# A change to a kernel

A Trainium2 kernel in raw Bass. Each change is traced through the code before it is run; then its result is given, and at the end why.

## The inputs

From the reference program:

~~~python
kernel_name = 'mk_gnn_resnorm_d4_gnn_r64_0a89d3'
~~~

The reference program's inputs, by name, type and shape:

~~~text
x: float32 [100000, 48]
src: int32 [25000]
dst: int32 [25000]
edge_attr_40: float32 [25000, 40]
edge_attr_48: float32 [25000, 48]
edge_weight: float32 [25000]
node_type_119: int32 [100000]
node_vec: float32 [100000]
L0_gnn_eps: float32 [1]
L1_gnn_W: float32 [48, 48]
L1_gnn_b: float32 [48]
L2_gnn_W: float32 [48, 48]
L2_gnn_b: float32 [48]
L3_gnn_W1: float32 [48, 40]
L3_gnn_b1: float32 [48]
L3_gnn_W2: float32 [48, 48]
L3_gnn_b2: float32 [48]
L3_gnn_emb: float32 [119, 32]
L3_gnn_adaptW: float32 [32, 32]
L3_gnn_gamma: float32 [48]
L3_gnn_beta: float32 [48]
~~~

## The kernel

This version passes the check below. Parts that the changes do not touch are left out, as marked.

~~~python
from contextlib import ExitStack, contextmanager
import concourse.bass as bass
from concourse import mybir
P = 128
D = 48
N = 100000
CN = 784
NP = P * CN
E = 25000
CE = 196
EP = P * CE
R = 28
H = 14
NBLK = CE // R
DBLK = CN // R
PER = DBLK // NBLK
XW = 52
RW = 98
A_DIM = 40
Z = 120
G = 32
EPS = 1e-5
SORT_C = 256
SORT_P = EP // SORT_C
SKIP = float(1 << 20)
HALF_NODES = NP // 2
F32 = mybir.dt.float32
I32 = mybir.dt.int32
# ... lines 29 to 31 left out
    def __init__(self, sem, step=1):
        self.sem, self.step, self.n, self.turn = sem, step, 0, 0
    def add(self):
        self.n += self.step
        return self.step
    def up(self, times=1):
        self.n += self.step * times
        return self.now()
    def now(self):
        return self.turn + self.n
def sort_turns():
    now, turns = 0, []
    for m in range(1, 16):
        if m > 8:
            turns.append(now)
            now = (now + 1 + m - 8) % 2
            turns.append(now)
            now = (now + 1) % 2
        now = (now + min(m, 8)) % 2
    return turns, now
@contextmanager
def loop(eng, times, per):
    with eng.Fori(0, times) as i:
        before = {c: c.n for c in per}
        for c, k in per.items():
            c.turn = i * (k * c.step)
        yield i
        for c, k in per.items():
            assert c.n - before[c] == k * c.step, (c.sem, c.n - before[c], k * c.step)
            c.turn = 0
    for c, k in per.items():
        c.n = before[c] + times * k * c.step
def bass_gnn(nc, A, OUT):
    ALU, ACT, X = mybir.AluOpType, mybir.ActivationFunctionType, mybir.AxisListType.X
    ctx = ExitStack()
    with ctx:
        def sb(name, shape, dt=F32):
            return ctx.enter_context(nc.sbuf_tensor(name, shape, dt))
# ... lines 70 to 82 left out
        SRT = dram("sorted_src", [P * SORT_C + 2], I32)
        def blk(table, k, w=D):
            return table.rearrange("(p c) d -> p c d", p=P)[:, bass.ds(k * R, R), 0:w]
        MG = sb("MG", [P, 1 + CE, D])
        M = MG[:, 1:1 + CE, :]
        XS = sb("XS", [P, CE, D])
        GX = sb("GX", [P, CE, D + 2])
        ring = sb("ring", [P, 2, H, RW])
        idx = sb("idx", [P, 2, H], I32)
        sumb = sb("sumb", [P, 2, D * (H + 1)])
        din = sb("din", [P, 2, R * XW])
        du = sb("du", [P, 2, R, D])
        sq = sb("sq", [P, 2, R, D])
# ... lines 96 to 102 left out
        c2s = sb("c2s", [P, 1])
        srs = sb("srs", [P, 2, R])
        deg = sb("deg", [P, CN])
        srcI = sb("srcI", [P, CE], I32)
        dstI = sb("dstI", [P, CE], I32)
        dstS = sb("dstS", [P, CE], I32)
        key = sb("key", [P, CE])
        keyn = sb("keyn", [P, CE])
        cont = sb("cont", [P, CE])
# ... lines 112 to 114 left out
        cnt = sb("cnt", [P, CE])
        put = sb("put", [P, CE], I32)
        zs = sb("zs", [P, CE])
        zd = sb("zd", [P, CE])
        nv = sb("nv", [P, CE])
        dg = sb("dg", [P, CE])
        t0 = sb("t0", [P, CE])
# ... lines 122 to 124 left out
        ident = sb("ident", [P, P])
        identb = sb("identb", [P, P], BF16)
# ... lines 127 to 130 left out
        w2b = sb("w2b", [97, 96])
# ... lines 132 to 139 stand in the diff
        psgn = sb("psgn", [P, 8])
        va = sb("va", [P, SORT_C])
        vb = sb("vb", [P, SORT_C])
        zero1 = sb("zero1", [P, 1])
# ... lines 144 to 147 left out
        gflat = GX[:, :, :].rearrange("p c w -> p (c w)")
# ... lines 149 to 154 left out
        embT = gflat[0:G, 6000:6000 + Z]
        adT = gflat[0:G, 6200:6200 + G]
        dy = gflat[:, 3000:3000 + 2 * R * D].rearrange("p (h c d) -> p h c d", h=2, d=D)
        ohs = du[:, :, :, :].rearrange("p h c d -> p (h c d)")[:, 0:R * Z // 2].bitcast(BF16).rearrange(
            "p (c z) -> p c z", z=Z)
        ohd = sq[:, :, :, :].rearrange("p h c d -> p (h c d)")[:, 0:R * Z // 2].bitcast(BF16).rearrange(
# ... lines 161 to 178 stand in the diff
        psA, psB, psC, psG = ps("psA"), ps("psB"), ps("psC"), ps("psG")
        psO = [ps("psO0"), ps("psO1"), psA, psB]
        S = {n: sem(n) for n in (
# ... lines 182 to 185 left out
            "centered", "squared", "var_ready", "std_ready",
            "fill0", "fill1", "ring_free", "kept", "scanned", "xs_free", "sc0", "sc1", "stage_free",
            "rows_ready", "rows_new", "idx_ready", "s_done",
            "h_ready", "trans", "hT_ready", "mm", "mm_used", "ask_act", "act_done", "ask_pe", "pe_done",
            "mlp_ld", "mlp_free", "hots", "mlp_t", "mlp_a", "mlp_o", "mlp_g", "mlp_used",
            "rec_ready", "rec_st", "srt_ready", "srt_st", "srt_ld")}
        FROM_DMA = ("consts", "edges", "ea48", "xa_ld0", "xa_ld1", "ld0", "ld1", "st0", "st1",
                    "fill0", "fill1", "sc0", "sc1", "mlp_ld", "rec_st", "srt_st", "srt_ld")
        def views(*names):
            return [Count(S[n], 16 if n in FROM_DMA else 1) for n in names]
        block = ctx.enter_context(nc.Block())
        @block.sync
        def _(sp):
            consts, edges, ea48 = views("consts", "edges", "ea48")
            for to, of in ((srcI[:, :], A["src"][1:EP + 1]), (dstI[:, :], A["dst"][1:EP + 1]),
                           (t0[:, :].bitcast(I32), A["dst"][2:EP + 2]), (cnt[:, :].bitcast(I32), A["dst"][0:EP]),
                           (ew, A["ew"])):
                sp.dma_start(to, of.rearrange("(p c) -> p c", p=P)).then_inc(edges.sem, edges.add())
# ... lines 204 to 210 stand in the diff
            sp.dma_start(c2e[:, :], A["eps"].broadcast_to([P, 1])).then_inc(consts.sem, consts.add())
            sp.dma_start(M, A["ea48"].rearrange("(p c) d -> p c d", p=P)).then_inc(ea48.sem, ea48.add())
            ld, st = views("ld0", "ld1"), views("st0", "st1")
            xld = views("xa_ld0", "xa_ld1")
# ... lines 215 to 222 left out
            with loop(sp, DBLK // 2 - 1, {xld[0]: 1, xld[1]: 1, st[0]: 1, st[1]: 1, col_ready: 2}) as i:
                for h in range(2):
                    xa_store(h, 2 * i + h)
                for h in range(2):
                    sp.wait_ge(st[h].sem, st[h].now())
                    xa_load(h, 2 * i + 2 + h)
            for h in range(2):
                xa_store(h, DBLK - 2 + h)
# ... lines 231 to 236 stand in the diff
                sp.dma_start(din[:, h, 0:R * w], blk(table, k, w).rearrange("p c d -> p (c d)")).then_inc(ld[h].sem, ld[h].add())
            def store(h, k, tables):
                sp.wait_ge(out_ready.sem, out_ready.up())
                for buf, table in tables:
                    sp.dma_start(blk(table, k), buf[:, h, :, :]).then_inc(st[h].sem, st[h].add())
            def dense(table, w, tables, before=None):
# ... lines 243 to 254 left out
                for h in range(2):
                    sp.wait_ge(st[h].sem, st[h].now())
                sp.sem_inc(S["short_done"], 1)
# ... lines 258 to 279 stand in the diff
                sp.wait_ge(s_done.sem, s_done.up(2))
            dense(X2, D, [(do, X3), (do, X3C)], scattered)
            dense(X3C, D, [(do, OUT)])
            sp.wait_ge(s_done.sem, s_done.up(2))
        @block.gpsimd
        def _(pool):
# ... lines 286 to 333 left out
            scatter(X2)
# ... lines 335 to 342 stand in the diff
            scatter(OUT)
        @block.scalar
        def _(act):
# ... lines 346 to 375 left out
            def take(h, uses):
                act.wait_ge(fill[h].sem, fill[h].up(H))
                for to, of in uses:
                    nc.scalar.activation(to, of, ACT.Copy).then_inc(own.sem, own.add())
                act.wait_ge(own.sem, own.now())
                act.sem_inc(S["ring_free"], 1)
                act.sem_inc(S["kept"], 1)
# ... lines 383 to 391 left out
            def norm(units, scale=1.0 / D):
                squares(units)
                roots(units, scale)
# ... lines 395 to 406 left out
            def function(of, what=ACT.Sqrt):
# ... lines 408 to 431 stand in the diff
                for q in range(PER // 2):
# ... lines 433 to 441 left out
            with loop(act, NBLK - 1, {stage_free: 2, rows_new: 1, centered: PER, var_ready: PER, trans: 4 * PER}) as i:
# ... lines 443 to 466 stand in the diff
                give_back(2 * i + 1, 1)
# ... lines 468 to 505 left out
        def _(pe):
# ... lines 507 to 517 left out
            def product(blocks, weights):
# ... lines 519 to 529 left out
                for k in range(4 * len(blocks)):
# ... lines 531 to 533 left out
                    for j in range(2 if g == 3 else 4):
                        last = T.matmul(psO[g][:, j * 96:(j + 1) * 96], hT[0:97, g % 2, j * P:(j + 1) * P],
                                        weights[:, :], start=True, stop=True)
# ... lines 537 to 543 stand in the diff
            def count_edges(g, start, stop):
                pe.wait_ge(hot.sem, hot.up())
                for c in range(2):
                    last = T.matmul((psA, psB)[c][:, 0:CN // 2], ohp[:, g, :],
                                    ohc[:, g, c * (CN // 2):(c + 1) * (CN // 2)],
                                    start=start, stop=stop, skip_group_check=True)
                last.then_inc(S["counted"], 1)
            for g in range(4):
                count_edges(g, g == 0, False)
            with loop(pe, CE // 4 - 2, {hot: 4}) as i:
                for g in range(4):
# ... lines 555 to 560 stand in the diff
                ld[h].n = 16 * DBLK // 2
            with loop(pe, NBLK, {ld[0]: PER // 2, ld[1]: PER // 2, hT_ready: 4 * PER, mm_used: 4 * PER}) as i:
# ... lines 563 to 597 stand in the diff
                    last.then_inc(S["mlp_g"], 1)
# ... lines 599 to 604 left out
                    product([(su_rows, None)], weights)
# ... lines 606 to 616 stand in the diff
            products(w2b)
# ... lines 618 to 620 left out
        def _(dve):
            V = nc.vector
            own, = views("dve")
            def one(instruction):
                instruction.then_inc(own.sem, own.add())
                dve.wait_ge(own.sem, own.now())
            def along(t, w=D):
                return t.unsqueeze(2).broadcast_to([P, t.shape[1], w])
# ... lines 629 to 635 left out
            def ask_act():
                dve.sem_inc(S["ask_act"], 1)
                dve.wait_ge(act_done.sem, act_done.up())
            def ask_pe():
                dve.sem_inc(S["ask_pe"], 1)
                dve.wait_ge(pe_done.sem, pe_done.up())
# ... lines 642 to 646 left out
            dve.wait_ge(S["consts"], 16 * 17)
            one(V.tensor_scalar(c2e[:, :], c2e[:, :], 2.0, None, ALU.add))
            one(V.tensor_scalar(rows[:, 0, :], rows[:, 0, :], 0.0, None, ALU.max))
            dve.sem_inc(S["init"], 1)
# ... lines 651 to 657 stand in the diff
                one(V.tensor_copy(to[:, :], psG[0:D + 1, 0:P]))
            def order(key, after, before):
                V.tensor_tensor(end[:, :], key, after, ALU.not_equal).then_inc(own.sem, own.add())
                one(V.tensor_tensor(cont[:, :], key, before, ALU.is_equal))
                V.tensor_scalar(carry[:, 0:1], end[:, CE - 1:CE], -1.0, 1.0, ALU.mult, ALU.add).then_inc(own.sem, own.add())
                one(V.tensor_scalar(pre[:, :], key, key[:, 0:1], cont[:, 0:1], ALU.is_equal, ALU.mult))
                one(V.tensor_scalar(suf[:, :], key, key[:, CE - 1:CE], carry[:, 0:1], ALU.is_equal, ALU.mult))
                flipped(fullT, pre[:, CE - 1:CE])
# ... lines 666 to 669 left out
                dve.sem_inc(S["idx_ready"], 1)
# ... lines 671 to 694 left out
                                    ).then_inc(S["hot"], 1)
# ... lines 696 to 701 stand in the diff
            def scan(h):
                part = slice(h * D * (H + 1), (h + 1) * D * (H + 1))
                return V.tensor_tensor_scan(sums_row[:, part], mask_row, terms_row[:, part], 0.0, ALU.mult, ALU.add)
# ... lines 705 to 717 stand in the diff
                                ).then_inc(own.sem, own.add())
# ... lines 719 to 721 left out
                one(V.tensor_scalar(terms[:, 0, :, 1:H + 1], terms[:, 0, :, 1:H + 1], 0.0, None, ALU.max))
# ... lines 723 to 728 stand in the diff
            def counts(of):
                one(V.tensor_tensor_scan(cnt[:, :], cont[:, :], of, 0.0, ALU.mult, ALU.add))
            def carries(with_counts):
                V.memset(shT[:, 0:1], 0.0).then_inc(own.sem, own.add())
                V.tensor_copy(tail[:, 0:D], M[:, CE - 1, :]).then_inc(own.sem, own.add())
# ... lines 734 to 744 left out
            def norm(units, factor=None, free=False, stores=False, keep=None):
                for h, x, u, out in units:
                    V.tensor_reduce(mu[:, h, :], x, X, ALU.add).then_inc(own.sem, own.add())
                dve.wait_ge(own.sem, own.now())
                for h, x, u, out in units:
                    V.scalar_tensor_tensor(u, along(mu[:, h, :]), -1.0 / D, x, ALU.mult, ALU.add
                                           ).then_inc(S["centered"], 1)
                for h, x, u, out in units:
                    dve.wait_ge(squared.sem, squared.up())
                    if free:
                        dve.sem_inc(S["in_free"], 1)
                    V.tensor_reduce(var[:, h, :], sq[:, h, :, :], X, ALU.add).then_inc(S["var_ready"], 1)
                for h, x, u, out in units:
                    dve.wait_ge(std_ready.sem, std_ready.up())
                    V.reciprocal(srs[:, h, :], std[:, h, :]).then_inc(own.sem, own.add())
                    if keep:
                        V.tensor_copy(keep(h), var[:, h, :]).then_inc(own.sem, own.add())
                dve.wait_ge(own.sem, own.now())
                for h, x, u, out in units:
                    if stores:
                        dve.wait_ge(st[h].sem, st[h].now())
                    if factor is None:
                        V.tensor_tensor(out, u, along(srs[:, h, :]), ALU.mult).then_inc(own.sem, own.add())
                    else:
                        V.scalar_tensor_tensor(out, u, factor, along(srs[:, h, :]), ALU.mult, ALU.mult
                                               ).then_inc(own.sem, own.add())
                dve.wait_ge(own.sem, own.now())
            NORM1, NORM2 = 3, 6
            DU = [du[:, h, :, :] for h in range(2)]
            DO = [do[:, h, :, :] for h in range(2)]
# ... lines 775 to 777 left out
            one(V.memset(t0[:, :], 1.0))
# ... lines 779 to 787 stand in the diff
                    norm([(h, wide(h, XW), DU[h], DO[h]) for h in range(2)], factor=c2e[:, 0:1], free=True, stores=True)
                    for h in range(2):
# ... lines 790 to 804 stand in the diff
# ... lines 805 to 824 left out
            V.tensor_copy(zbd, zd[:, :]).then_inc(own.sem, own.add())
# ... lines 826 to 829 left out
# ... lines 830 to 839 stand in the diff
                dve.sem_inc(S["hots"], 1)
                for g in range(R // 4):
# ... lines 842 to 864 stand in the diff
            ask_act()
# ... lines 866 to 868 left out
            def update_by_product():
                with loop(dve, NBLK, {own: 2 + 1 + NORM1, mm: 4, mm_used: 4, squared: 1, std_ready: 1}) as i:
# ... lines 871 to 876 left out
# ... lines 877 to 882 stand in the diff
                V.tensor_tensor_scan(M[:, ::-1, f], t0[:, ::-1], M[:, ::-1, f], 0.0, ALU.mult, ALU.add).then_inc(own.sem, own.add())
# ... lines 884 to 891 left out
            with loop(dve, NBLK, {own: 3}) as i:
                cols = bass.ds(i * R, R)
# ... lines 894 to 956 stand in the diff
            with loop(dve, NBLK, {own: 2 * (4 + NORM2), ld[0]: 2, ld[1]: 2, st[0]: 4, st[1]: 4,
# ... lines 958 to 1032 left out
def kernel(**inputs):
# ... lines 1034 to 1039 left out
    def padded(a, rows, width):
        out = np.zeros((rows, width), a.dtype)
        out[:a.shape[0], :a.shape[1]] = a
        return out
# ... lines 1044 to 1057 left out
    psgn = np.ones((P, 8), f32)
    psgn[:, 0] = 1 - 2 * (place & 1)
    for m in range(9, 16):
        now = (place >> (m - 8)) & 1 if m < 15 else 0
        psgn[:, m - 8] = (1 - 2 * now) * (1 - 2 * ((place >> (m - 9)) & 1))
# ... lines 1063 to 1069 stand in the diff
        "ident": np.eye(P, dtype=f32), "identb": np.eye(P).astype(ml_dtypes.bfloat16),
# ... lines 1071 to 1077 stand in the diff
        "eps": f["L0_gnn_eps"][None],
# ... lines 1079 to 1086 left out
~~~

## The check

Each version is built for the chip and then run in the instruction-level simulator with its race detector on. The run must end, and the outputs must be finite and agree with the reference within bounds. A version can fail by a data race, a semaphore race, a deadlock, NaN or inf, wrong values, a read of memory that it has not written, or a refusal by the build. The simulator fills memory that was never written with NaN and refuses most reads of bytes that still belong to an earlier tile.

## Change 1, to the kernel above

~~~diff
--- before.py
+++ after.py
@@ -132,8 +132,7 @@
         wm1 = sb("wm1", [A_DIM, D])
         bm1 = sb("bm1", [D, 1])
         wm2 = sb("wm2", [D + 1, D])
-        embw = sb("embw", [Z, G])
-        eaw = sb("eaw", [Z, G])
+        logit = sb("logit", [Z, 3, Z], BF16)
         rows = sb("rows", [P, 3, D])
         c2e = sb("c2e", [P, 1])
         lneps = sb("lneps", [P, 1])
@@ -161,18 +160,19 @@
             "p (c z) -> p c z", z=Z)
         zbs = du[:, :, :, :].rearrange("p h c d -> p (h c d)")[:, 1700:1700 + CE // 2].bitcast(BF16)
         zbd = du[:, :, :, :].rearrange("p h c d -> p (h c d)")[:, 1800:1800 + CE // 2].bitcast(BF16)
-        pos = din[:, 1, 0:SORT_C].bitcast(I32)
-        ea = din[:, 0, 0:R * A_DIM].rearrange("p (c a) -> p c a", a=A_DIM)
+        pos = gflat[:, 7000:7000 + SORT_C].bitcast(I32)
+        aez = gflat[0:G, 6800:6800 + Z]
+        pair_f = gflat[0:Z, 6400:6400 + Z]
+        part_f = gflat[0:Z, 6600:6600 + Z]
+        dflat = din[:, :, :].rearrange("p h w -> p (h w)")
+        eaT = [dflat[0:A_DIM, k * 512:(k + 1) * 512] for k in (0, 1, 2, 3, 0, 1, 2)]
         doflat = do[:, :, :, :].rearrange("p h c d -> p (h c d)")
-        eaT = doflat[0:A_DIM, 0:512]
         h1T = doflat[0:D + 1, 512:1024]
-        zT = doflat[0:Z, 1024:2048]
-        ejs = [doflat[:, 2048 + 128 * k:2048 + 128 * k + 4 * G].rearrange("p (c g) -> p c g", g=G) for k in range(2)]
-        prod = sq[:, 1, R - 4:R, 0:G]
+        zT = doflat[0:Z, 0:256].bitcast(BF16)
+        prod = sq[:, :, :, :].rearrange("p h c d -> p (h c d)")[:, 1700:1700 + 4 * Z].rearrange("p (c z) -> p c z", z=Z)
         gsum = doflat[:, 2400:2400 + 4 * D].rearrange("p (c d) -> p c d", d=D)
         lg = sb("lg", [P, 4])
         iotaz = sb("iotaz", [P, Z], BF16)
-        cib = sb("cib", [P, R])
         restT = sb("restT", [D + 1, P])
         ew = t1[:, :]
         psT = [ps("psT0"), ps("psT1")]
@@ -204,7 +204,7 @@
             sp.dma_start(vb[0:SORT_P, :].bitcast(I32), A["src"][1:EP + 1].rearrange("(p c) -> p c", p=SORT_P)).then_inc(edges.sem, edges.add())
             for to, name in ((iota, "iota"), (iotaz[:], "iotaz"), (ident[:], "ident"), (identb[:], "identb"),
                              (w1b[:], "w1b"), (w2b[:], "w2b"), (wm1[:], "wm1"), (bm1[:], "bm1"), (wm2[:], "wm2"),
-                             (embw[:], "emb"), (embT, "embT"), (adT, "adT"), (psgn[:], "psgn")):
+                             (embT, "embT"), (adT, "adT"), (psgn[:], "psgn"), (pos, "pos")):
                 sp.dma_start(to, A[name]).then_inc(consts.sem, consts.add())
             for j, name in enumerate(("b2", "gamma", "beta")):
                 sp.dma_start(rows[:, j, :], A[name].broadcast_to([P, D])).then_inc(consts.sem, consts.add())
@@ -231,6 +231,11 @@
             for h in range(2):
                 sp.wait_ge(st[h].sem, st[h].now())
             sp.sem_inc(S["xa_done"], 1)
+            srt_ready, srt_st, srt_ld = views("srt_ready", "srt_st", "srt_ld")
+            sp.wait_ge(srt_ready.sem, srt_ready.up())
+            sp.dma_start(SRT[1:P * SORT_C + 1].rearrange("(p c) -> p c", p=P), vb[:, :].bitcast(I32)).then_inc(srt_st.sem, srt_st.add())
+            sp.dma_start(SRT[0:1].rearrange("(p c) -> p c", p=1), zero1[0:1, 0:1].bitcast(I32)).then_inc(srt_st.sem, srt_st.add())
+            sp.wait_ge(srt_st.sem, srt_st.now())
             in_free, out_ready = views("in_free", "out_ready")
             def load(h, k, table, w):
                 sp.wait_ge(in_free.sem, in_free.up())
@@ -258,22 +263,19 @@
             dense(A["xaux"], XW, [(do, X1), (dy, Y1)])
             dense(X1, D, [(do, X2)])
             mld, mfree = views("mlp_ld", "mlp_free")
-            with loop(sp, NBLK, {mld: 1, mfree: 1}) as i:
-                sp.wait_ge(mfree.sem, mfree.up())
-                sp.dma_start(ea, A["ea40"].rearrange("(p c) a -> p c a", p=P)[:, bass.ds(i * R, R), :]).then_inc(mld.sem, mld.add())
-            sp.dma_start(pos, A["pos"]).then_inc(consts.sem, consts.add())
+            with loop(sp, NBLK, {mld: R // 4, mfree: R // 4}) as i:
+                for g in range(R // 4):
+                    sp.wait_ge(mfree.sem, mfree.up())
+                    sp.dma_start(eaT[g], A["ea40T"][:, bass.ds(i * (R // 4) + g, 1), :].rearrange("a g w -> a (g w)")
+                                 ).then_inc(mld.sem, mld.add())
             rec_ready, rec_st = views("rec_ready", "rec_st")
             recv = REC.rearrange("(p c) w -> p c w", p=P)
             sp.wait_ge(rec_ready.sem, rec_ready.up())
             sp.dma_start(recv[:, :, D:RW], GX[:, :, :]).then_inc(rec_st.sem, rec_st.add())
             sp.wait_ge(rec_ready.sem, rec_ready.up())
             sp.dma_start(recv[:, :, 0:D], M).then_inc(rec_st.sem, rec_st.add())
-            srt_ready, srt_st, srt_ld = views("srt_ready", "srt_st", "srt_ld")
             sp.wait_ge(srt_ready.sem, srt_ready.up())
-            sp.dma_start(SRT[1:P * SORT_C + 1].rearrange("(p c) -> p c", p=P), vb[:, :].bitcast(I32)).then_inc(srt_st.sem, srt_st.add())
-            sp.dma_start(SRT[0:1].rearrange("(p c) -> p c", p=1), zero1[0:1, 0:1].bitcast(I32)).then_inc(srt_st.sem, srt_st.add())
-            sp.wait_ge(srt_st.sem, srt_st.now())
-            for at, to in ((1, t0), (2, keyn), (0, cont)):
+            for at, to in ((1, zs), (2, zd), (0, cnt)):
                 sp.dma_start(to[:, :].bitcast(I32), SRT[at:at + EP].rearrange("(p c) -> p c", p=P)).then_inc(srt_ld.sem, srt_ld.add())
             s_done, = views("s_done")
             def scattered():
@@ -335,8 +337,10 @@
             pool.wait_ge(idx_ready.sem, idx_ready.up())
             gather(X2, D, srcI)
             pool.wait_ge(rec_st.sem, rec_st.up(2))
+            pool.wait_ge(idx_ready.sem, idx_ready.up())
             gather(REC, RW, dstI)
             pool.wait_ge(short_done.sem, short_done.up())
+            pool.wait_ge(idx_ready.sem, idx_ready.up())
             scatter(X3)
             gather(X3, D, dstS)
             pool.wait_ge(short_done.sem, short_done.up())
@@ -408,24 +412,40 @@
                 act.wait_ge(ask.sem, ask.up())
                 nc.scalar.activation(of, of, what).then_inc(S["act_done"], 1)
             pair = [(0, du[:, 0, :, :]), (1, du[:, 1, :, :])]
-            with loop(act, NBLK, {own: 4, fill[0]: H, fill[1]: H}) as i:
-                for h in range(2):
-                    cols = bass.ds((2 * i + h) * H, H)
-                    take(h, [(XS[:, cols, :], ring[:, h, :, 0:D]),
-                             (zs[:, cols], ring[:, h, :, D + 1].bitcast(I32))])
+            xld = views("xa_ld0", "xa_ld1")
+            def source_rows(c, h):
+                cols = bass.ds(c * H, H)
+                take(h, [(XS[:, cols, :], ring[:, h, :, 0:D]),
+                         (zs[:, cols], ring[:, h, :, D + 1].bitcast(I32))])
+            def degrees(k):
+                for h in range(2):
+                    act.wait_ge(xld[h].sem, xld[h].up())
+                    nc.scalar.activation(din[:, h, :].rearrange("p (c w) -> p c w", w=XW)[:, :, D + 3],
+                                         deg[:, bass.ds((k + h) * R, R)], ACT.Copy).then_inc(S["col_ready"], 1)
+            with loop(act, 3, {own: 4, fill[0]: H, fill[1]: H}) as i:
+                for h in range(2):
+                    source_rows(2 * i + h, h)
+            act.wait_ge(S["deg_done"], 1)
+            with loop(act, 3, {own: 4, fill[0]: H, fill[1]: H, xld[0]: 4, xld[1]: 4}) as i:
+                for h in range(2):
+                    degrees(8 * i + 4 * h)
+                    degrees(8 * i + 4 * h + 2)
+                    source_rows(2 * i + 6 + h, h)
+            for h in range(2):
+                degrees(24 + 2 * h)
+                source_rows(12 + h, h)
             function(deg[:, :])
-            with loop(act, NBLK, {own: 8, fill[0]: H, fill[1]: H, xs_free: 2, centered: PER + 1,
-                                  var_ready: PER + 1, ask: 1}) as i:
-                act.wait_ge(xs_free.sem, xs_free.up(2))
-                for h in range(2):
+            with loop(act, NBLK, {own: 8, fill[0]: H, fill[1]: H, xs_free: 2, centered: PER, var_ready: PER}) as i:
+                for h in range(2):
+                    norm(pair, c2s[:, 0:1])
+                    act.wait_ge(xs_free.sem, xs_free.up())
                     cols = bass.ds((2 * i + h) * H, H)
                     take(h, [(XS[:, cols, :], ring[:, h, :, 0:D]),
                              (nv[:, cols], ring[:, h, :, D]),
                              (zd[:, cols], ring[:, h, :, D + 1].bitcast(I32)),
                              (dg[:, cols], ring[:, h, :, D + 3])])
-                for _ in range(PER // 2):
-                    norm(pair, c2s[:, 0:1])
-                function(cib[:, :])
+            function(t0[:, :])
+            with loop(act, NBLK, {centered: 1, var_ready: 1}) as i:
                 norm([(0, su[:, :, :])])
             def short1(i, last=False):
                 to_stage(M, i)
@@ -443,24 +463,20 @@
                 short1(i)
             short1(NBLK - 1, True)
             function(t1[:, :], ACT.Sin)
-            mt, mo = views("mlp_t", "mlp_o")
-            with loop(act, NBLK, {mt: 3 * R // 4, mo: R // 4, fill[0]: H, fill[1]: H, spread: 6, scanned: 2,
-                                  returned: 2}) as i:
+            mt, = views("mlp_t")
+            mfree = S["mlp_free"]
+            with loop(act, NBLK, {mt: 2 * R // 4, fill[0]: H, fill[1]: H, spread: 6, scanned: 2, returned: 2}) as i:
+                def one_hots():
+                    act.wait_ge(mt.sem, mt.up())
+                    nc.scalar.activation(zT, psO[0][0:Z, 0:256].bitcast(BF16), ACT.Copy).then_inc(S["mlp_a"], 1)
                 take_terms(2 * i, 0)
-                def operands():
+                one_hots()
+                for g in range(R // 4):
                     act.wait_ge(mt.sem, mt.up())
-                    nc.scalar.activation(zT, psO[0][0:Z, :].bitcast(BF16), ACT.Copy).then_inc(S["mlp_a"], 1)
-                    act.wait_ge(mt.sem, mt.up())
-                    nc.scalar.activation(eaT, psT[0][0:A_DIM, :], ACT.Copy).then_inc(S["mlp_a"], 1)
-                operands()
-                for g in range(R // 4):
-                    act.wait_ge(mo.sem, mo.up())
-                    nc.scalar.activation(ejs[g % 2], (psB, psC)[g % 2][:, 4 * G:8 * G].rearrange("p (c g) -> p c g", g=G),
-                                         ACT.Copy).then_inc(S["mlp_a"], 1)
-                    act.wait_ge(mt.sem, mt.up())
+                    act.sem_inc(mfree, 1)
                     nc.scalar.activation(h1T[0:D, :], psA[0:D, :], ACT.Silu, bias=bm1[:, 0:1]).then_inc(S["mlp_a"], 1)
                     if g + 1 < R // 4:
-                        operands()
+                        one_hots()
                     if g == 2:
                         give_back(2 * i, 0)
                         take_terms(2 * i + 1, 1)
@@ -537,7 +553,9 @@
                     last.then_inc(S["mm"], 1)
                     if k + 2 < 4 * len(blocks):
                         turn(k + 2)
-            T.matmul(psG[0:Z, 0:G], embT[:, :], adT[:, :], start=True, stop=True).then_inc(S["pe_done"], 1)
+            T.matmul(psG[0:G, 0:Z], adT, embT, start=True, stop=True).then_inc(S["pe_done"], 1)
+            pe.wait_ge(ask.sem, ask.up())
+            T.matmul(psG[0:Z, 0:Z], embT, aez, start=True, stop=True).then_inc(S["pe_done"], 1)
             flip()
             flip()
             pe.sem_inc(S["counted"], 4)
@@ -555,6 +573,11 @@
                     count_edges(g, False, False)
             for g in range(4):
                 count_edges(g, False, g == 3)
+            for n in sort_turns()[0]:
+                pe.wait_ge(ask.sem, ask.up())
+                for h in range(2):
+                    last = T.transpose(psT[0][:, h * P:(h + 1) * P], (vb, va)[n][:, h * P:(h + 1) * P], ident[:, :])
+                last.then_inc(S["pe_done"], 1)
             flip()
             flip_back(0)
             for h in range(2):
@@ -563,35 +586,31 @@
                 for _ in range(PER // 2):
                     product([(din[:, h, :], h) for h in range(2)], w1b)
             hots, mld, ma, mused = views("hots", "mlp_ld", "mlp_a", "mlp_used")
-            with loop(pe, NBLK, {hots: 1, mld: 1, ma: 4 * R // 4, mused: R // 4}) as i:
-                def operands(g):
-                    for k, oh in enumerate((ohs, ohd)):
-                        for j in range(4):
-                            last = T.transpose(psO[0][0:Z, :].bitcast(BF16)[:, (4 * k + j) * P:(4 * k + j + 1) * P],
-                                               oh[:, 4 * g + j, :], identb[:, :])
-                    last.then_inc(S["mlp_t"], 1)
+            with loop(pe, NBLK, {hots: 1, mld: R // 4, ma: 2 * R // 4, mused: R // 4}) as i:
+                def one_hots(g):
                     for j in range(4):
-                        last = T.transpose(psT[0][0:A_DIM, j * P:(j + 1) * P], ea[:, 4 * g + j, :], ident[:, :])
+                        last = T.transpose(psO[0][0:Z, 0:256].bitcast(BF16)[:, j * P:(j + 1) * P],
+                                           ohs[:, 4 * g + j, :], identb[:, :])
                     last.then_inc(S["mlp_t"], 1)
                 pe.wait_ge(hots.sem, hots.up())
-                pe.wait_ge(mld.sem, mld.up())
                 pe.sem_inc(S["pe_turns"], 1)
-                operands(0)
+                one_hots(0)
                 for g in range(R // 4):
                     bank = (psB, psC)[g % 2]
                     pe.wait_ge(ma.sem, ma.up())
                     pe.wait_ge(mused.sem, mused.up())
+                    pe.sem_inc(S["pe_turns"], 1)
                     for j in range(4):
-                        T.matmul(bank[:, j * G:(j + 1) * G], zT[:, j * P:(j + 1) * P], embw[:, :], start=True, stop=True)
-                        last = T.matmul(bank[:, (4 + j) * G:(5 + j) * G], zT[:, (4 + j) * P:(5 + j) * P], eaw[:, :],
-                                        start=True, stop=True)
+                        for part in range(3):
+                            last = T.matmul(bank[:, j * Z:(j + 1) * Z], zT[:, j * P:(j + 1) * P], logit[:, part, :],
+                                            start=part == 0, stop=part == 2)
                     last.then_inc(S["mlp_o"], 1)
+                    pe.wait_ge(mld.sem, mld.up())
+                    pe.sem_inc(S["pe_turns"], 1)
+                    T.matmul(psA[0:D, :], wm1[:, :], eaT[g], start=True, stop=True).then_inc(S["mlp_t"], 1)
+                    if g + 1 < R // 4:
+                        one_hots(g + 1)
                     pe.wait_ge(ma.sem, ma.up())
-                    pe.sem_inc(S["pe_turns"], 1)
-                    T.matmul(psA[0:D, :], wm1[:, :], eaT, start=True, stop=True).then_inc(S["mlp_t"], 1)
-                    if g + 1 < R // 4:
-                        operands(g + 1)
-                    pe.wait_ge(ma.sem, ma.up(2))
                     for j in range(4):
                         last = T.matmul((psG, psT[1])[g % 2][:, j * D:(j + 1) * D],
                                         h1T[:, j * P:(j + 1) * P], wm2[:, :], start=True, stop=True)
@@ -606,11 +625,6 @@
             products(w1b)
             flip()
             flip_back(1)
-            for n in sort_turns()[0]:
-                pe.wait_ge(ask.sem, ask.up())
-                for h in range(2):
-                    last = T.transpose(psT[0][:, h * P:(h + 1) * P], (vb, va)[n][:, h * P:(h + 1) * P], ident[:, :])
-                last.then_inc(S["pe_done"], 1)
             flip()
             flip()
             flip_back(0)
@@ -651,7 +665,14 @@
             dve.sem_inc(mm_used.sem, mm_used.up(4))
             dve.sem_inc(S["in_free"], 2)
             dve.wait_ge(pe_done.sem, pe_done.up())
-            one(V.tensor_copy(eaw[:, :], psG[0:Z, 0:G]))
+            one(V.tensor_copy(aez, psG[0:G, 0:Z]))
+            ask_pe()
+            one(V.tensor_copy(pair_f, psG[0:Z, 0:Z]))
+            for part in range(3):
+                one(V.tensor_copy(logit[:, part, :], pair_f))
+                if part < 2:
+                    one(V.tensor_copy(part_f, logit[:, part, :]))
+                    one(V.tensor_tensor(pair_f, pair_f, part_f, ALU.subtract))
             def flipped(to, column):
                 one(V.tensor_copy(tail[:, :], column.broadcast_to([P, D + 1])))
                 ask_pe()
@@ -696,6 +717,7 @@
             dve.wait_ge(counted.sem, counted.up(4))
             V.tensor_copy(deg[:, 0:CN // 2], psA[:, 0:CN // 2]).then_inc(own.sem, own.add())
             one(V.tensor_copy(deg[:, CN // 2:CN], psB[:, 0:CN // 2]))
+            dve.sem_inc(S["deg_done"], 1)
             mask_row, terms_row, sums_row = (t.rearrange("p d c -> p (d c)") for t in (
                 mask[:, :, :], terms[:, :, :, :].rearrange("p h d c -> p (h d) c"),
                 sums[:, :, :, :].rearrange("p h d c -> p (h d) c")))
@@ -705,13 +727,51 @@
             def summed(h, parts=3):
                 dve.wait_ge(spread.sem, spread.up(parts))
                 scan(h).then_inc(S["scanned"], 1)
+            one(V.tensor_copy(va[0:SORT_P, :], vb[0:SORT_P, :].bitcast(I32)))
+            one(V.memset(vb[96:P, :], 3.4028234e38))
+            one(V.tensor_scalar(vb[0:SORT_P, :], va[0:SORT_P, :], float(HALF_NODES), float(65536 - HALF_NODES),
+                                ALU.is_ge, ALU.mult))
+            one(V.scalar_tensor_tensor(va[0:SORT_P, :], va[0:SORT_P, :], 256.0, vb[0:SORT_P, :], ALU.add, ALU.add))
+            vi = vb[0:SORT_P, :].bitcast(I32)
+            one(V.tensor_copy(vi, va[0:SORT_P, :]))
+            one(V.tensor_scalar(vi, vi, 15, None, ALU.logical_shift_left))
+            one(V.tensor_tensor(vi, vi, pos[0:SORT_P, :], ALU.bitwise_or))
+            now = [vb, va]
+            def compare(d):
+                lo, hi = (now[0][:, :].rearrange("p (b two d) -> p b two d", two=2, d=d)[:, :, j, :] for j in range(2))
+                a, b = (now[1][:, :].rearrange("p (b two d) -> p b two d", two=2, d=d)[:, :, j, :] for j in range(2))
+                V.tensor_tensor(a, lo, hi, ALU.min).then_inc(own.sem, own.add())
+                one(V.tensor_tensor(b, lo, hi, ALU.max))
+                now.reverse()
+            def turned():
+                dve.sem_inc(S["ask_pe"], 1)
+                dve.wait_ge(pe_done.sem, pe_done.up())
+                one(V.tensor_copy(now[1][:, :], psT[0][:, 0:SORT_C]))
+                now.reverse()
+            def negate(m):
+                v = now[0][:, :].rearrange("p (b two d) -> p b two d", two=2, d=1 << m)[:, :, 1, :]
+                one(V.tensor_scalar(v, v, -1.0, None, ALU.mult))
+            for m in range(1, 16):
+                if m >= 9:
+                    one(V.tensor_scalar(now[0][:, :], now[0][:, :], psgn[:, m - 8:m - 7], None, ALU.mult))
+                elif m == 8:
+                    negate(7)
+                    one(V.tensor_scalar(now[0][:, :], now[0][:, :], psgn[:, 0:1], None, ALU.mult))
+                else:
+                    if m > 1:
+                        negate(m - 1)
+                    negate(m)
+                if m > 8:
+                    turned()
+                    for b in range(m - 9, -1, -1):
+                        compare(1 << b)
+                    turned()
+                for b in range(min(m, 8) - 1, -1, -1):
+                    compare(1 << b)
+            assert now[0] is vb
+            dve.sem_inc(S["srt_ready"], 1)
             dve.wait_ge(S["ea48"], 16)
-            with loop(dve, DBLK // 2, {own: 6, xld[0]: 1, xld[1]: 1, kept: 1, st[0]: 1, st[1]: 1}) as i:
-                for h in range(2):
-                    dve.wait_ge(xld[h].sem, xld[h].up())
-                    V.tensor_copy(din[:, h, :].rearrange("p (c w) -> p c w", w=XW)[:, :, D + 3],
-                                  deg[:, bass.ds((2 * i + h) * R, R)]).then_inc(S["col_ready"], 1)
-                    st[h].n += 16
+            with loop(dve, 2 * NBLK, {own: 6, kept: 1}) as i:
                 dve.wait_ge(kept.sem, kept.up())
                 cols = bass.ds(i * H, H)
                 V.tensor_tensor(terms[:, 0, :, 1:H + 1].rearrange("p d c -> p c d"), M[:, cols, :], XS[:, cols, :], ALU.add
@@ -723,6 +783,9 @@
                 one(scan(0))
                 dve.sem_inc(S["xs_free"], 1)
                 one(V.tensor_copy(M[:, cols, :], sums[:, 0, :, 1:H + 1].rearrange("p d c -> p c d")))
+            for h in range(2):
+                st[h].n = 16 * DBLK // 2
+                dve.wait_ge(st[h].sem, st[h].now())
             one(V.tensor_scalar(deg[:, :], deg[:, :], 1.0, None, ALU.max))
             ask_act()
             one(V.reciprocal(deg[:, :], deg[:, :]))
@@ -779,9 +842,8 @@
             counts(t0[:, :])
             carries(True)
             one(V.scalar_tensor_tensor(c2s[:, :], c2e[:, :], 1.0 / D, c2e[:, :], ALU.mult, ALU.mult))
-            per = {own: 2 * NORM2 + 6 + NORM1, ld[0]: 2, ld[1]: 2, st[0]: 4, st[1]: 4, kept: 2,
-                   squared: PER + 1, std_ready: PER + 1, act_done: 1}
-            with loop(dve, NBLK, per) as i:
+            with loop(dve, NBLK, {own: 2 * NORM2, ld[0]: 2, ld[1]: 2, st[0]: 4, st[1]: 4,
+                                  squared: PER, std_ready: PER}) as i:
                 for q in range(PER // 2):
                     for h in range(2):
                         dve.wait_ge(ld[h].sem, ld[h].up())
@@ -790,15 +852,16 @@
                         V.tensor_tensor(dy[:, h, :, :], DO[h], along(deg[:, bass.ds((PER * i + 2 * q + h) * R, R)]), ALU.mult
                                         ).then_inc(S["out_ready"], 1)
                         st[h].n += 32
-                dve.wait_ge(kept.sem, kept.up(2))
+            dve.wait_ge(kept.sem, kept.up(2 * NBLK))
+            one(V.tensor_scalar(t0[:, :], dg[:, :], 1.0, None, ALU.max))
+            ask_act()
+            one(V.reciprocal(t0[:, :], t0[:, :]))
+            with loop(dve, NBLK, {own: 4 + NORM1, squared: 1, std_ready: 1}) as i:
                 cols = bass.ds(i * R, R)
-                V.tensor_scalar(cib[:, :], dg[:, cols], 1.0, None, ALU.max).then_inc(own.sem, own.add())
                 carried(cols)
-                ask_act()
-                V.reciprocal(cib[:, :], cib[:, :]).then_inc(own.sem, own.add())
                 one(V.scalar_tensor_tensor(su[:, :, :], XS[:, cols, :], c2e[:, 0:1], M[:, cols, :], ALU.mult, ALU.add))
                 norm([(0, su[:, :, :], su[:, :, :], XS[:, cols, :])])
-                one(V.tensor_tensor(M[:, cols, :], XS[:, cols, :], along(cib[:, :]), ALU.mult))
+                one(V.tensor_tensor(M[:, cols, :], XS[:, cols, :], along(t0[:, cols]), ALU.mult))
                 dve.sem_inc(S["rows_new"], 1)
             def taken(h, x):
                 for g in range(4):
@@ -830,10 +893,10 @@
             ask_act()
             one(V.scalar_tensor_tensor(t1[:, :], t1[:, :], 1.0, t0[:, :], ALU.add, ALU.mult))
             one(V.tensor_tensor(t1[:, :], t1[:, :], nv[:, :], ALU.mult))
-            dve.sem_inc(S["mlp_free"], 1)
+            dve.sem_inc(S["mlp_free"], 3)
             dve.sem_inc(S["mlp_used"], 2)
-            ma, mg = views("mlp_a", "mlp_g")
-            with loop(dve, NBLK, {own: 2 + 4 * R // 4, ma: 4 * R // 4, mg: R // 4, spread: 6}) as i:
+            mo, mg = views("mlp_o", "mlp_g")
+            with loop(dve, NBLK, {own: 2 + 4 * R // 4, mo: R // 4, mg: R // 4, spread: 6}) as i:
                 cols = bass.ds(i * R, R)
                 V.tensor_tensor(ohs, down(iotaz[:, :]), along(zbs[:, cols], Z), ALU.is_equal).then_inc(own.sem, own.add())
                 one(V.tensor_tensor(ohd, down(iotaz[:, :]), along(zbd[:, cols], Z), ALU.is_equal))
@@ -842,23 +905,22 @@
                     if g in (0, 4):
                         summed(g // 4)
                     c4 = bass.ds(i * R + 4 * g, 4)
-                    dve.wait_ge(ma.sem, ma.up(3 if g == 0 else 4))
-                    one(V.tensor_tensor(prod, (psB, psC)[g % 2][:, 0:4 * G].rearrange("p (c g) -> p c g", g=G),
-                                        ejs[g % 2], ALU.mult))
+                    dve.wait_ge(mo.sem, mo.up())
+                    one(V.tensor_tensor(prod, (psB, psC)[g % 2][:, 0:4 * Z].rearrange("p (c z) -> p c z", z=Z),
+                                        ohd[:, 4 * g:4 * g + 4, :], ALU.mult))
                     one(V.tensor_reduce(lg[:, :], prod, X, ALU.add))
                     dve.wait_ge(mg.sem, mg.up())
                     one(V.tensor_tensor(gsum, (psG, psT[1])[g % 2][:, 0:4 * D].rearrange(
                         "p (c d) -> p c d", d=D), along(lg[:, :]), ALU.add))
                     dve.sem_inc(S["mlp_used"], 1)
                     one(V.tensor_tensor(GX[:, c4, 0:D], gsum, along(t1[:, c4]), ALU.mult))
-                ma.n += 1
-                dve.sem_inc(S["mlp_free"], 1)
             dve.wait_ge(returned.sem, returned.up(2 * NBLK))
             V.tensor_copy(GX[:, :, D], nv[:, :]).then_inc(own.sem, own.add())
             one(V.tensor_copy(GX[:, :, D + 1].bitcast(I32), dstI[:, :]))
             dve.sem_inc(S["rec_ready"], 1)
             carries(False)
             one(V.tensor_scalar(t0[:, :], cnt[:, :], 1.0, None, ALU.max))
+            dve.sem_inc(S["srt_ready"], 1)
             ask_act()
             one(V.reciprocal(t0[:, :], t0[:, :]))
             one(V.tensor_scalar(t1[:, :], dg[:, :], 1.0, None, ALU.max))
@@ -877,6 +939,14 @@
                     norm([(0, DU[0], DU[0], XS[:, cols, :])])
                     dve.sem_inc(S["rows_new"], 1)
             update_by_product()
+            dve.wait_ge(S["srt_ld"], 16 * 3)
+            V.tensor_copy(dstS[:, :], zs[:, :].bitcast(I32)).then_inc(own.sem, own.add())
+            one(V.tensor_scalar(zs[:, :].bitcast(I32), zs[:, :].bitcast(I32), 15, None, ALU.logical_shift_right))
+            one(V.tensor_copy(zs[:, :], zs[:, :].bitcast(I32)))
+            one(V.tensor_scalar(keyn[:, :], zs[:, :], 65536.0, -float(65536 - HALF_NODES), ALU.is_ge, ALU.mult))
+            one(V.scalar_tensor_tensor(key[:, :], zs[:, :], -256.0, keyn[:, :], ALU.add, ALU.add))
+            one(V.tensor_copy(srcI[:, :], key[:, :]))
+            dve.sem_inc(S["idx_ready"], 1)
             one(V.tensor_tensor(M, XS[:, :, :], along(end[:, :]), ALU.mult))
             one(V.tensor_scalar(t0[:, :], end[:, :], -1.0, 1.0, ALU.mult, ALU.add))
             for f in range(D):
@@ -894,63 +964,16 @@
                 carried(cols, suf)
                 one(V.tensor_tensor(M[:, cols, :], M[:, cols, :], along(t1[:, cols]), ALU.mult))
             dve.sem_inc(S["rec_ready"], 1)
-            one(V.tensor_copy(va[0:SORT_P, :], vb[0:SORT_P, :].bitcast(I32)))
-            one(V.memset(vb[96:P, :], 3.4028234e38))
-            one(V.tensor_scalar(vb[0:SORT_P, :], va[0:SORT_P, :], float(HALF_NODES), float(65536 - HALF_NODES),
-                                ALU.is_ge, ALU.mult))
-            one(V.scalar_tensor_tensor(va[0:SORT_P, :], va[0:SORT_P, :], 256.0, vb[0:SORT_P, :], ALU.add, ALU.add))
-            vi = vb[0:SORT_P, :].bitcast(I32)
-            one(V.tensor_copy(vi, va[0:SORT_P, :]))
-            one(V.tensor_scalar(vi, vi, 15, None, ALU.logical_shift_left))
-            dve.wait_ge(S["consts"], 16 * 18)
-            one(V.tensor_tensor(vi, vi, pos[0:SORT_P, :], ALU.bitwise_or))
-            now = [vb, va]
-            def compare(d):
-                lo, hi = (now[0][:, :].rearrange("p (b two d) -> p b two d", two=2, d=d)[:, :, j, :] for j in range(2))
-                a, b = (now[1][:, :].rearrange("p (b two d) -> p b two d", two=2, d=d)[:, :, j, :] for j in range(2))
-                V.tensor_tensor(a, lo, hi, ALU.min).then_inc(own.sem, own.add())
-                one(V.tensor_tensor(b, lo, hi, ALU.max))
-                now.reverse()
-            def turned():
-                dve.sem_inc(S["ask_pe"], 1)
-                dve.wait_ge(pe_done.sem, pe_done.up())
-                one(V.tensor_copy(now[1][:, :], psT[0][:, 0:SORT_C]))
-                now.reverse()
-            def negate(m):
-                v = now[0][:, :].rearrange("p (b two d) -> p b two d", two=2, d=1 << m)[:, :, 1, :]
-                one(V.tensor_scalar(v, v, -1.0, None, ALU.mult))
-            for m in range(1, 16):
-                if m >= 9:
-                    one(V.tensor_scalar(now[0][:, :], now[0][:, :], psgn[:, m - 8:m - 7], None, ALU.mult))
-                elif m == 8:
-                    negate(7)
-                    one(V.tensor_scalar(now[0][:, :], now[0][:, :], psgn[:, 0:1], None, ALU.mult))
-                else:
-                    if m > 1:
-                        negate(m - 1)
-                    negate(m)
-                if m > 8:
-                    turned()
-                    for b in range(m - 9, -1, -1):
-                        compare(1 << b)
-                    turned()
-                for b in range(min(m, 8) - 1, -1, -1):
-                    compare(1 << b)
-            assert now[0] is vb
-            dve.sem_inc(S["srt_ready"], 1)
             dve.wait_ge(S["srt_ld"], 16 * 3)
             dve.wait_ge(S["s_done"], 2)
-            one(V.tensor_scalar(dstI[:, :], t0[:, :].bitcast(I32), 0x7FFF, None, ALU.bitwise_and))
-            for t in (t0, keyn, cont):
+            one(V.tensor_scalar(dstI[:, :], dstS[:, :], 0x7FFF, None, ALU.bitwise_and))
+            dve.sem_inc(S["idx_ready"], 1)
+            for t in (zd, cnt):
                 V.tensor_scalar(t[:, :].bitcast(I32), t[:, :].bitcast(I32), 15, None, ALU.logical_shift_right).then_inc(own.sem, own.add())
             dve.wait_ge(own.sem, own.now())
-            V.tensor_copy(key[:, :], t0[:, :].bitcast(I32)).then_inc(own.sem, own.add())
-            V.tensor_copy(dg[:, :], keyn[:, :].bitcast(I32)).then_inc(own.sem, own.add())
-            one(V.tensor_copy(cnt[:, :], cont[:, :].bitcast(I32)))
-            order(key[:, :], dg[:, :], cnt[:, :])
-            one(V.tensor_scalar(t0[:, :], key[:, :], 65536.0, -float(65536 - HALF_NODES), ALU.is_ge, ALU.mult))
-            one(V.scalar_tensor_tensor(key[:, :], key[:, :], -256.0, t0[:, :], ALU.add, ALU.add))
-            one(V.tensor_copy(srcI[:, :], key[:, :]))
+            V.tensor_copy(keyn[:, :], zd[:, :].bitcast(I32)).then_inc(own.sem, own.add())
+            one(V.tensor_copy(dg[:, :], cnt[:, :].bitcast(I32)))
+            order(zs[:, :], keyn[:, :], dg[:, :])
             writers(key[:, :])
             one(V.memset(t0[:, :], 1.0))
             counts(t0[:, :])
@@ -1063,7 +1086,9 @@
     arrays = {
         "xaux": xaux,
         "src": edges(f["src"]), "dst": edges(f["dst"]),
-        "ea48": padded(f["edge_attr_48"], EP, D), "ea40": padded(f["edge_attr_40"], EP, A_DIM),
+        "ea48": padded(f["edge_attr_48"], EP, D), "ea40T": np.ascontiguousarray(
+            padded(f["edge_attr_40"], EP, A_DIM).reshape(P, CE // 4, 4, A_DIM).transpose(3, 1, 2, 0)
+        ).reshape(A_DIM, CE // 4, 4 * P),
         "ew": padded(f["edge_weight"][:, None], EP, 1)[:, 0],
         "iota": np.tile(np.arange(CN, dtype=np.int16), (P, 1)),
         "iotaz": np.tile(np.arange(Z), (P, 1)).astype(ml_dtypes.bfloat16),
@@ -1071,7 +1096,7 @@
         "w1b": twice(f["L1_gnn_W"], f["L1_gnn_b"]), "w2b": twice(f["L2_gnn_W"], f["L2_gnn_b"]),
         "wm1": np.ascontiguousarray(f["L3_gnn_W1"].T), "bm1": f["L3_gnn_b1"][:, None],
         "wm2": np.concatenate([f["L3_gnn_W2"].T, f["L3_gnn_b2"][None]]),
-        "emb": padded(f["L3_gnn_emb"], Z, G), "embT": np.ascontiguousarray(padded(f["L3_gnn_emb"], Z, G).T),
+        "embT": np.ascontiguousarray(padded(f["L3_gnn_emb"], Z, G).T),
         "adT": np.ascontiguousarray(f["L3_gnn_adaptW"].T),
         "psgn": psgn, "pos": np.arange(P * SORT_C, dtype=np.int32).reshape(P, SORT_C),
         "b2": f["L2_gnn_b"][None], "gamma": f["L3_gnn_gamma"][None], "beta": f["L3_gnn_beta"][None],
~~~

### Trace

1. Hunks in order.
- SBUF: `embw` and `eaw` go, `logit` [120,3,120] BF16 comes.
- Views: `pos`, `aez`, `pair_f`, `part_f` go into `gflat`; seven `eaT` views over four slots of `din`; `zT`, `prod` move; `ejs` goes, and so does the tensor `cib`.
- SP: consts list swaps `emb` for `pos`; the SRT store moves before the dense passes; the MLP loads become 7 per block on `mlp_ld`/`mlp_free`; SRT loads go to `zs`, `zd`, `cnt`.
- Pool: two more `idx_ready` waits.
- ACT: degrees written by ACT; square root moved to `t0`; MLP copies reduced.
- PE: pair product; sort transposes earlier; MLP with three logit parts.
- DVE: logit split, `deg_done`, sort moved up, per-block loop split, MLP loop, early `srcI`, a wait on `srt_ld` added.
- Host: `ea40T`, no `emb`.

2. Is the wait `dve.wait_ge(S["consts"], 16 * 17)` still the total? Names: iota, iotaz, ident, identb, w1b, w2b, wm1, bm1, wm2, embT, adT, psgn, pos = 13. Three rows and `c2e` make 17. The old wait for an 18th went with the old `pos` load. `pos` is complete before `init`.

3. `gflat` is 196*50 = 9800 columns. `dy` spans 3000 to 5688, `embT` 6000 to 6120, `adT` to 6232, `pair_f` 6400 to 6520, `part_f` to 6720, `aez` to 6920, `pos` 7000 to 7256. These are disjoint. Lines 149 to 154 are left out, so other views there cannot be placed.

4. Logit algebra: the first product gives W @ embT as [32,120] in `psG[0:G, 0:Z]`; DVE copies it to `aez`, asks, and PE forms `embT.T @ aez`. The second matmul waits for the ask, so it overwrites psG only after the copy. DVE splits the result into three BF16 parts, each under `one`. Selecting row zs by the one-hot matmul and column zd by `ohd` gives the earlier bilinear form. The bank takes 4*120 = 480 fp32, within 512; each j closes its three-part group before the next starts. By the Trainium skill's PSUM page, a start clears written-bits and not data, so completed columns survive.

5. Sort order: DVE sends `deg_done`, then sorts. `turned()` runs twice for m = 9 to 15, 14 asks, and PE's moved loop has 14 turns from `sort_turns()[0]`, placed after the counts and before the next flips. Asks and replies match. `srt_ready` rises to 1, and SP stores SRT before the dense passes. This closes.

6. Degrees: the second ACT loop calls `degrees` at 8i, 8i+2, 8i+4, 8i+6; three trips cover 0 to 23, the tail 24 to 27. That is 28 blocks, with each `xld` at 4 per trip. DVE rewrites `deg` only after `st[h]` reaches 16*14, which follows `col_ready` and hence ACT's reads. This closes.

7. `eaT` slots go 0,1,2,3,0,1,2 per block. The closest reuse is three loads (g = 6 slot 2, next g = 2). `mlp_free` starts at 3 and rises after each psA matmul, so load n waits for matmul n-3. The bytes are safe from overwriting. Is the completion wait safe? Up to three loads share `mlp_ld`, while PE does `pe.wait_ge(mld.sem, mld.up())` for 16, 32, 48. The Trainium skill's DMA page warns that two DMAs in flight on one semaphore can let a later DMA's partial increments meet an earlier DMA's wait. After the initial 3, loads 0, 1, 2 can all be in flight when PE waits for 16. This suspicion stays open: a possible semaphore race, depending on completion timing.

8. MLP hand-offs: PE g = 0 waits `mlp_a` 1 (zT), issues bank, psA matmul (`mlp_t` 2), one-hots 1 (`mlp_t` 3), waits `mlp_a` 2 (Silu). ACT rewrites zT only at `mlp_t` 3, behind the bank matmuls; matmuls complete in program order by the Trainium skill's TensorE page. psB is reused at g = 2 after `mlp_used` 3, which needs DVE's g = 0. At g = 6 no further one-hots go out, so two `mlp_t` per g hold: 14 per trip. `prod` at 1700 to 2180 of `sq` lies above `ohd`'s 1680.

9. SRT and REC handshakes after the MLP. SP in order:
`sp.wait_ge(rec_ready.sem, rec_ready.up())` for 1, then the GX store;
`sp.wait_ge(rec_ready.sem, rec_ready.up())` for 2, then the M store;
`sp.wait_ge(srt_ready.sem, srt_ready.up())` for 2, then the three `srt_ld` loads.
DVE in order: `dve.sem_inc(S["rec_ready"], 1)` after GX is finished (value 1); `carries(False)`; `t0` from `cnt`; `dve.sem_inc(S["srt_ready"], 1)` (value 2); `update_by_product()`; then the new `dve.wait_ge(S["srt_ld"], 16 * 3)`.
Only after that wait come the `M` products, the reverse scans, the `carried` loop, and the second `dve.sem_inc(S["rec_ready"], 1)`.

10. Can SP reach the loads first? Its second `rec_ready` wait needs 2 while the value is 1. The printed source of the second increment stands behind DVE's wait for `srt_ld` 48. The three `srt_ld` DMAs stand behind SP's wait in the same SP stream. Could a left-out line raise `rec_ready`? The second increment announces final `M` for `recv[:, :, 0:D]`, and `M` is still rewritten after DVE's wait; an earlier hidden increment would release that store onto unfinished rows, and the passing kernel's two waits match the two printed increments. The old version had no such cycle: its `srt_ld` wait stood after the second `rec_ready`. So `srt_ld` remains 0, SP and DVE wait for each other for ever. The raised `srt_ready` does not help, as SP has not come to that wait.

11. Remaining places. Pool's later `idx_ready` waits meet increments after `srcI`, after `dstI`, and in the later writers call, whose increment line 669/670 shows. The raw int32 copy to `dstS` carries values above 2^24; the VectorE page says integer operands convert to fp32, yet also describes an INT32 copy as moving the same bytes, so it does not settle this. It lies behind the cycle anyway.

12. Ranking: the shared `mlp_ld` semaphore is met earlier in the run but is a possible race that depends on completion timing and on what the detector counts. The cycle SP (`rec_ready` 2) to DVE (`srt_ld` 48) holds on every schedule. The forecast is a deadlock, with a semaphore race on `mlp_ld` as the second candidate.

Verdict before the run: it deadlocks (chance of passing: 4 in 100).

### Result

The version failed with a semaphore race.

~~~text
SemaphoreRace: PE (I-3186) waits for semaphore $151 mlp_ld >= 16, which can be met by SP (I-284) (incremented it to 16) and also by SP (I-300) (incremented it to 48): on hardware the wait may pass after either.
~~~

## Trying a fix

Step 7 found it: PE (I-3186) waits for `mlp_ld` 16, while SP's DMAs I-284 and I-300, incrementing to 16 and 48, can overlap. SP must await each load before issuing another; the slots and prefetch stay. The cycle in step 10 is mended by loading SRT before awaiting `rec_ready` 2.

~~~diff
--- before.py
+++ after.py
@@ -269,13 +269,14 @@
                     sp.dma_start(eaT[g], A["ea40T"][:, bass.ds(i * (R // 4) + g, 1), :].rearrange("a g w -> a (g w)")
                                  ).then_inc(mld.sem, mld.add())
+                    sp.wait_ge(mld.sem, mld.now())
             rec_ready, rec_st = views("rec_ready", "rec_st")
             recv = REC.rearrange("(p c) w -> p c w", p=P)
             sp.wait_ge(rec_ready.sem, rec_ready.up())
             sp.dma_start(recv[:, :, D:RW], GX[:, :, :]).then_inc(rec_st.sem, rec_st.add())
-            sp.wait_ge(rec_ready.sem, rec_ready.up())
-            sp.dma_start(recv[:, :, 0:D], M).then_inc(rec_st.sem, rec_st.add())
             sp.wait_ge(srt_ready.sem, srt_ready.up())
             for at, to in ((1, zs), (2, zd), (0, cnt)):
                 sp.dma_start(to[:, :].bitcast(I32), SRT[at:at + EP].rearrange("(p c) -> p c", p=P)).then_inc(srt_ld.sem, srt_ld.add())
+            sp.wait_ge(rec_ready.sem, rec_ready.up())
+            sp.dma_start(recv[:, :, 0:D], M).then_inc(rec_st.sem, rec_st.add())
             s_done, = views("s_done")
             def scattered():
~~~

Each later `mlp_ld` increment now follows the increments that PE's wait counts, and `now()` leaves the seven adds per trip unchanged. SP can still run up to three loads ahead of the matmuls. SRT loads now need only `srt_ready` 2, which DVE sends before its own `srt_ld` wait. The risks are left-out readers of `zs`, `zd` or `cnt` after `srt_ready`, and the raw copy to `dstS`. A pass is somewhat more likely than not. Chance of passing: 62 in 100.

The patched version failed with a data race.

~~~text
RaceCondition: Single-core race (core 0)
WRITE(XS) without proper synchronization with prior op READ(XS) which is DVE instruction #1637, but this WRITE is only synchronized with DVE instructions through #1636.
Prior Instruction I-5484 : DVE TensorTensor out=[dt.float32@MG_set+48:[[9456, 128], [1, 9408]]] in=[dt.float32@XS_set:[[9408, 128], [1, 9408]], dt.float32@end_set:[[196, 128], [1, 196], [0, 48]]] op=AluOpType.mult  update:S[dve]++1
Current Instruction I-2503 : ACT Activation out=[dt.float32@XS_set:R[Activation_tmp_2501][[9408, 128], [1, 672]]] in=[dt.float32@ring_set:[[2744, 128], [98, 14], [1, 48]], 0, 1, 0] func=ActivationFunctionType.Copy  update:S[act]++1
~~~

### A second try, on top of the first

The run shows that the first faults, the `mlp_ld` race and the cycle, are gone; another that they hid now shows. DVE #1637 (I-5484) is `one(V.tensor_tensor(M, XS[:, :, :], along(end[:, :]), ALU.mult))`. The change put `dve.sem_inc(S["idx_ready"], 1)` directly before it. That releases Pool's `gather(X2, D, srcI)`, whose rows likely reach ACT's left-out copies through `ring`. ACT's I-2503 copies 14 rows, 672 elements, from `ring` into `XS`, synchronized with DVE only through #1636. So XS can be overwritten while DVE still reads it. One repair is to release the gather after that read. Moving the increment behind the product supplies this, since `one` waits for completion, and keeps the gather ahead of the scans. The second `idx_ready` increment already follows `s_done`, and the one in `writers` follows later still.

~~~diff
--- before.py
+++ after.py
@@ -948,6 +948,6 @@
             one(V.scalar_tensor_tensor(key[:, :], zs[:, :], -256.0, keyn[:, :], ALU.add, ALU.add))
             one(V.tensor_copy(srcI[:, :], key[:, :]))
+            one(V.tensor_tensor(M, XS[:, :, :], along(end[:, :]), ALU.mult))
             dve.sem_inc(S["idx_ready"], 1)
-            one(V.tensor_tensor(M, XS[:, :, :], along(end[:, :]), ALU.mult))
             one(V.tensor_scalar(t0[:, :], end[:, :], -1.0, 1.0, ALU.mult, ALU.add))
             for f in range(D):
~~~

The product finishes before `idx_ready` rises, so Pool's gather and the ACT copy that it releases come behind DVE's read of `XS`. The printed scans and the `carried` loop after it work on `M`. The increment count stays the same and no wait stands between the two swapped lines, so no new cycle arises. Left-out readers of `XS`, later hand-offs of `cnt` and `dstS`, and values past this point remain risks; a pass is likelier than a failure. Chance of passing: 68 in 100.

The patched version passed the check.

The pass confirms the release behind the product, a cure that gives up the gather's overlap with it. The first try's SP wait ends overlap between loads. Not "SP must await each load": a semaphore for each of the four slots would also have met the rule. Neither mend of the first try was run alone, nor was the patched version run on a chip. Not "only `srt_ready` 2": SP's loads also stand behind `rec_ready` 1. Against "no wait stands between": `one` waits on `own`. The route through ACT's left-out copies was guessed.

## Why change 1 failed

The deciding rule is the one behind the DMA page's warning in step 7: where a wait counts only some of the loads in flight on one semaphore, each load that it does not count needs its own semaphore, or has to be ordered after the increments that the wait counts or after the wait itself. The passing kernel used one credit and one load per block; the next credit came only after PE had consumed the load.

The chip is exposed too. `eaT` has 40 partitions, so by that page likely k = 10, and SP writes the remaining 6 at once. Three loads give 18, so 16 can be reached before any data lands (not run).

The second fault has its own rule: a signal that lets another engine reuse a buffer has to follow the last read of it, unless another wait orders the reuse after that read, even when the signal is named for an index. In the kernel before the change, the increment that released `gather(X2, D, srcI)` stood in `writers`, far behind the product that reads `XS`.

The trace in hindsight. Step 7 found the first fault, with the right three loads and the right page, but closed with "depending on completion timing". Step 12 repeated "a possible race" and placed the deadlock above it. The check lists a semaphore race as a failure in itself, and three unordered increments on `mlp_ld` follow from `mlp_free` starting at 3, on any schedule. PE's wait also precedes the SP and DVE cycle in the run, so ranking by which is met first already gave the semaphore race. The 40-partition arithmetic, 3 * 6 = 18, was not done and would have firmed step 7.

The cycle of steps 9 and 10 follows from the printed lines, but no run showed it: the race came first, and the first try removed both.

Step 11 matched the counts of `idx_ready` and did not ask what the early increment releases: DVE's next line still read `XS`. Its doubt about the copy into `dstS` did not hold up the check, which the patched version passes with that copy in place.

To carry over. When a single-credit DMA load becomes several in flight, check that no two loads on one semaphore can be outstanding when a consumer waits for the first. Where a later load's increment is ordered neither after that wait nor after the increments it counts, treat it as a certain semaphore race, ranked by where that wait stands in the run. When a signal moves earlier, list every buffer that the released work overwrites and find its last reader.
